# A change to a kernel

A Trainium2 kernel in raw Bass. Each change is traced through the code before it is run; then its result is given, and at the end why.

## The inputs

From the reference program:

~~~python
kernel_name = 'mk_lm_tower_d1_tok_ids512_r4_0ba816'
~~~

The reference program's inputs, by name, type and shape:

~~~text
x: int32 [8, 1024]
L0_tok_w: float32 [50257, 128]
L0_attn_Wq: float32 [128, 128]
L0_attn_Wk: float32 [128, 128]
L0_attn_Wv: float32 [128, 128]
L0_attn_Wo: float32 [128, 128]
L0_ffn_gate_w: float32 [64, 128]
L0_ffn_w1: float32 [64, 128, 64]
L0_ffn_w3: float32 [64, 128, 64]
L0_ffn_w2: float32 [64, 64, 128]
L0_ffn_sw1: float32 [128, 128]
L0_ffn_sw3: float32 [128, 128]
L0_ffn_sw2: float32 [128, 128]
~~~

## The kernel

This version passes the check below. Parts that the changes do not touch are left out, as marked.

~~~python
from contextlib import ExitStack
import concourse.bass as bass
from concourse import mybir
F32, BF16, I32, U32 = mybir.dt.float32, mybir.dt.bfloat16, mybir.dt.int32, mybir.dt.uint32
ALU = mybir.AluOpType
ACT = mybir.ActivationFunctionType
AX = mybir.AxisListType
P = 128
HEADS, HD = 8, 16
PAIRS = HEADS // 2
W = 64
EPS = 1e-5
SCALE = HD ** -0.5
MASKED = 1e30
CAP, ROUTE_SCALE = 256, 2.5
DEPTH = 4
HEAD_ROUNDS, TAIL_ROUNDS = 3, 3
GATHER, NORM1, PROJ, SCORE, VALUE, ATTN, OUTP, NORM2, GATE, ROUTE, SCATTER = range(11)
def lm_tower(nc, x, tok_w, Wq, Wk, Wv, Wo, gate_w, w1, w3, w2, sw1, sw3, sw2, out):
    BATCH, SEQ = x.shape
    E, D, H = w1.shape
    TILES = BATCH * SEQ // P
    SEQ_TILES = SEQ // P
    LOOPS = TILES // DEPTH - HEAD_ROUNDS
    EPAIRS = E // 2
    GROUPS = TILES // DEPTH
    SLOTS = E * CAP
    ROW = D + 4
    VW = 2 * HD + 1
    ZCOLS = 8 * ROW
    NO_ROW = 2 * BATCH * SEQ
    assert D == P and SEQ_TILES % 8 == 0 and 2 * H == P and E == W
    out_rows = out.rearrange("b s d -> (b s) d")
    xslots = nc.dram_tensor("xslots", [SLOTS, ROW], F32, kind="Internal").ap()
    ytok = nc.dram_tensor("ytok", [2 * BATCH * SEQ, D], F32, kind="Internal").ap()
    ctx = ExitStack()
    with ctx:
        def sb(name, shape, dt=F32):
            return ctx.enter_context(nc.sbuf_tensor(name, shape, dt))
        def sem(name):
            return ctx.enter_context(nc.semaphore(name))
        ident = sb("ident", [P, P])
        identb = sb("identb", [P, P], BF16)
        before = sb("before", [P, P], BF16)
        base = sb("base", [P, E], BF16)
        count = sb("count", [P, E], BF16)
        onesb = sb("onesb", [P, P], BF16)
        masks = sb("masks", [P, 2, 4, W], BF16)
        qscale = sb("qscale", [P, 2])
        limit_at = sb("limit_at", [P, E, 2])
# ... lines 51 to 54 left out
        neghalf = sb("neghalf", [P, 2])
        epscol = sb("epscol", [P, 2])
        zeros = sb("zeros", [P, ZCOLS])
        raw = sb("raw", [P, 4, P])
        wo_perm = sb("wo_perm", [P, P])
# ... lines 60 to 80 left out
        KT = sb("KT", [P, 2, DEPTH, W])
        QT = sb("QT", [P, 2, 2, 2, W])
        V = sb("V", [P, DEPTH, 2, PAIRS * VW])
# ... lines 84 to 92 left out
        top = sb("top", [P, 8])
        topi = sb("topi", [P, 8], U32)
        limit = sb("limit", [P, 3])
        pick = sb("pick", [P, 2, 2, E], BF16)
        rank = sb("rank", [P, 2, E])
        seat, over = sb("seat", [P, 2]), sb("over", [P, 2])
        slot = sb("slot", [P, DEPTH, 2], I32)
        xs = sb("xs", [P, DEPTH, 4, ROW])
        other = sb("other", [P, DEPTH, 4])
        row_f = sb("row_f", [P, DEPTH, 4])
        row_i = sb("row_i", [P, DEPTH, 4], I32)
        w13 = sb("w13", [P, DEPTH, 2, 2, H])
        w2s = sb("w2s", [P, DEPTH, P])
        xsT = sb("xsT", [P, 2, 4 * P])
        silu = sb("silu", [P, 2, 4, H])
        hid = sb("hid", [P, 2, 2, 2, H])
        hidT = sb("hidT", [P, 2, 2 * P])
        ys = sb("ys", [P, DEPTH, 4 * P])
        silu_sh, hid_sh = sb("silu_sh", [P, 2 * P]), sb("hid_sh", [P, 2 * P])
        wait_holder = sb("wait_holder", [P, 1])
        ysel = sb("ysel", [P, DEPTH, DEPTH, 2 * P])
        ps = ctx.enter_context(nc.psum_tensor("ps", [P, 8, 512], F32))
        def S(pair):
            return ps[:, pair, 0:2 * P]
        def PT(half):
            return ps[:, 4 + half, :]
        p_v = ps[:, 4, 0:P]
        p_xT, p_turn, p_x2T = ps[:, 6, 0:P], ps[:, 6, P:3 * P], ps[:, 6, 3 * P:4 * P]
        p_q, p_k, p_log = ps[:, 6, 0:P], ps[:, 6, P:2 * P], ps[:, 6, 2 * P:2 * P + E]
        p_wo, p_rank = ps[:, 7, 0:P], ps[:, 7, P:P + E]
        p_o = ps[:, 7, 0:2 * PAIRS * VW]
        consts_ready = sem("consts_ready")
        pool_setup = sem("pool_setup")
        dve_setup = sem("dve_setup")
        weights_in = sem("weights_in")
        ids_in = sem("ids_in")
        shared_in = sem("shared_in")
        setup_T, ids_ready, ids_T, wo_ready, act_setup = (
            sem("setup_T"), sem("ids_ready"), sem("ids_T"), sem("wo_ready"), sem("act_setup"))
        zeroed, ytok_zeroed = sem("zeroed"), sem("ytok_zeroed")
        id_picked = sem("id_picked")
        gathered = [sem(f"gathered{r}") for r in range(DEPTH)]
# ... lines 135 to 167 left out
        N_IDENT, N_POOL_SETUP, N_DVE_SETUP, N_WEIGHTS, N_ZERO = 2, 16, 16, 5, SLOTS // (P * 8)
        def place(i, u, k):
            s = DEPTH * HEAD_ROUNDS + u - k
            return DEPTH * i + s, i + s // DEPTH, s % DEPTH
        def live(t):
            return not isinstance(t, int) or 0 <= t < TILES
        def past(t, lag):
            return not isinstance(t, int) or t >= lag
        def rounds(eng, step):
            for i in range(-HEAD_ROUNDS, 0):
                for u in range(DEPTH):
                    step(i, u)
            with eng.Fori(0, LOOPS) as i:
                for u in range(DEPTH):
                    step(i, u)
            for i in range(LOOPS, LOOPS + TAIL_ROUNDS):
                for u in range(DEPTH):
                    step(i, u)
        def tile_cols(t, n=P):
            return bass.ds(t * n, n)
        def pair_rounds(eng, step, depth):
            for u in range(DEPTH):
                step(0, u)
            with eng.Fori(1, EPAIRS // DEPTH) as i:
                for u in range(DEPTH):
                    step(i, u)
            for u in range(depth - 1):
                step(EPAIRS // DEPTH, u)
        def pair_place(i, u, k):
            return DEPTH * i + (u - k), i + (u - k) // DEPTH, (u - k) % DEPTH
        def pair_live(j):
            return not isinstance(j, int) or 0 <= j < EPAIRS
        block = ctx.enter_context(nc.Block())
        @block.sync
        def _(sp):
# ... lines 203 to 207 left out
            def load_weights(j, r):
                sp.dma_start(w13[:, r, :, 0, :], w1[bass.ds(j * 2, 2)].rearrange("e d h -> d e h")).then_inc(w_in[r], 16)
                sp.dma_start(w13[:, r, :, 1, :], w3[bass.ds(j * 2, 2)].rearrange("e d h -> d e h")).then_inc(w_in[r], 16)
                sp.dma_start(w2s[:, r, :], w2[bass.ds(j * 2, 2)].rearrange("e h d -> (e h) d")).then_inc(w_in[r], 16)
            def load_slots(j, r):
                sp.dma_start(xs[:, r, :, :].rearrange("p (e i) f -> p e (i f)", e=2),
                             xslots[bass.ds(j * (2 * CAP), 2 * CAP), :].rearrange("(e p i) f -> p e (i f)", e=2, i=2)
                             ).then_inc(xs_in[r], 16)
            def step(i, u):
                t, q, r = place(i, u, NORM1)
                if live(t):
                    sp.wait_ge(gathered[r], 16 * (q + 1))
                    sp.dma_start(hres[:, tile_cols(t)], hg[:, r, :]).then_inc(res_saved[r], 16)
                t, q, r = place(i, u, GATE)
                if live(t):
                    sp.wait_ge(mix_ready, t + 3)
                    sp.dma_start(x2T_all[:, tile_cols(t)], mixT[:, r % 2, 1, :]).then_inc(x2T_saved[r % 2], 16)
                n = DEPTH * (i + HEAD_ROUNDS) + u - 1
                if isinstance(i, int) and 0 <= n < N_ZERO // 2:
                    for h in (2 * n, 2 * n + 1):
                        sp.dma_start(xslots[h * 8 * P:(h + 1) * 8 * P, :].rearrange("(p a) d -> p (a d)", p=P),
                                     zeros[:, :]).then_inc(zeroed, 16)
                n = DEPTH * (i - LOOPS) + u
                if isinstance(i, int) and 0 <= n < 8:
                    for h in (2 * n, 2 * n + 1):
                        rows = NO_ROW // 16
                        sp.dma_start(ytok[h * rows:(h + 1) * rows, :].rearrange("(p a) d -> p (a d)", p=P),
                                     zeros[:, 0:rows * D // P]).then_inc(ytok_zeroed, 16)
                if isinstance(i, int) and n == 8:
                    sp.dma_start(shared13[:, 0, :], sw1).then_inc(shared_in, 16)
                    sp.dma_start(shared13[:, 1, :], sw3).then_inc(shared_in, 16)
                    sp.dma_start(shared2[:, :], sw2).then_inc(shared_in, 16)
                    for r in range(DEPTH):
                        load_weights(r, r)
            rounds(sp, step)
            for r in range(DEPTH):
                sp.wait_ge(scattered[r], 32 * (TILES // DEPTH))
            for r in range(DEPTH):
                load_slots(r, r)
            def refill(j, r):
                if not isinstance(j, int) or j + DEPTH < EPAIRS:
                    sp.wait_ge(xsT_done, j + 1)
                    sp.wait_ge(tags_read, j + 1)
                    load_slots(j + DEPTH, r)
                if not isinstance(j, int) or 2 <= j < EPAIRS - 2:
                    sp.wait_ge(y_done, j - 1)
                    load_weights(j + 2, (r + 2) % DEPTH)
            for r in range(DEPTH):
# ... lines 256 to 261 left out
            def load_y(g, r):
                sp.dma_start(ysel[:, r, :, :],
                             ytok[bass.ds(g * (2 * DEPTH * P), 2 * DEPTH * P), :].rearrange("(n p k) d -> p n (k d)", p=P, k=2)
                             ).then_inc(y_in[r], 16)
            def store(g):
                sp.wait_ge(complete, g + 1)
                sp.dma_start(out_rows[bass.ds(g * (DEPTH * P), DEPTH * P), :].rearrange("(n p) d -> p n d", p=P),
                             hres[:, tile_cols(g, DEPTH * P)].rearrange("p (n d) -> p n d", d=D)).then_inc(stored, 16)
            for r in range(DEPTH):
                sp.wait_ge(y_out[r], 64 * (EPAIRS // DEPTH))
            for r in range(DEPTH):
                load_y(r, r)
            with sp.Fori(0, GROUPS // DEPTH - 1) as i:
                for r in range(DEPTH):
                    store(DEPTH * i + r)
                    load_y(DEPTH * (i + 1) + r, r)
            for r in range(DEPTH):
                store(GROUPS - DEPTH + r)
            sp.wait_ge(stored, 16 * GROUPS)
            sp.wait_ge(zeroed, 16 * N_ZERO)
            sp.wait_ge(ytok_zeroed, 16 * 16)
        @block.gpsimd
        def _(pool):
            done = [0]
            def link(ins):
                done[0] += 1
                ins.then_inc(pool_setup, 1)
                pool.wait_ge(pool_setup, done[0])
            link(pool.memset(ident[:, :], 0.0))
            link(pool.affine_select(out=ident[:, :], in_=ident[:, :], compare_op=ALU.not_equal, fill=1.0, base=0,
                                    pattern=[[-1, P]], channel_multiplier=1))
            assert done[0] == N_IDENT
            pool.memset(zeros[:, :], 0.0).then_inc(consts_ready, 1)
            link(pool.memset(onesb[:, :], 1.0))
            link(pool.memset(masks[:, :, :, :], 0.0))
            for half in range(2):
                rows = slice(half * W, half * W + W)
                for n, c in ((0, 2), (1, 1), (1, 2)):
                    pool.affine_select(out=masks[rows, n, c, :], in_=masks[rows, n, c, :], compare_op=ALU.is_ge,
                                       fill=MASKED, base=-1, pattern=[[1, W]], channel_multiplier=-1)
                for n, c in ((0, 0), (0, 3), (1, 0), (1, 3)):
                    ins = pool.affine_select(out=masks[rows, n, c, :], in_=masks[rows, n, c, :], compare_op=ALU.is_ge,
                                             fill=MASKED, base=0, pattern=[[-1, W]], channel_multiplier=1)
                link(ins)
            pool.wait_ge(id_picked, DEPTH)
            for r in range(DEPTH):
                pool.indirect_dma_start(out=hg[:, r, :], out_offset=None, in_=tok_w[:, :],
                                        in_offset=bass.IndirectOffsetOnAxis(ap=row_id[:, r:r + 1], axis=0)
                                        ).then_inc(gathered[r], 16)
            link(pool.memset(masks[:, 0, 1, :], MASKED))
            link(pool.affine_select(out=before[:, :], in_=onesb[:, :], compare_op=ALU.is_ge, fill=0.0, base=-1,
                                    pattern=[[1, P]], channel_multiplier=-1))
            link(pool.iota(expert_noi[:, :], pattern=[[1, E]], base=0, channel_multiplier=0))
            link(pool.iota(tagsi[:, :], pattern=[[2 * P, TILES]], base=-NO_ROW, channel_multiplier=2))
            link(pool.memset(neghalf[:, :], -0.5))
            link(pool.memset(epscol[:, :], EPS))
            link(pool.memset(limit[:, :], 0.0))
            link(pool.memset(count[:, :], 0.0))
# ... lines 320 to 322 left out
            def step(i, u):
                t, q, r = place(i, u, GATHER)
                if live(t) and past(t, DEPTH):
                    pool.wait_ge(id_picked, t + 1)
                    pool.wait_ge(xn_ready, t - DEPTH + 1)
                    pool.wait_ge(res_saved[r], 16 * q)
                t, q, r = place(i, u, SCATTER)
                if live(t):
                    pool.wait_ge(slot_ready, t + 1)
                    if isinstance(t, int) and t == 0:
                        pool.wait_ge(zeroed, 16 * N_ZERO)
                a, _, ar = place(i, u, NORM1)
                b, _, _ = place(i, u, NORM2)
                if live(a) or live(b):
# ... lines 337 to 339 left out
                    if live(b):
                        pool.wait_ge(aggr2, b + 1)
                    pool.tensor_tensor(rs[:, ar % 2, 0, lo:hi], mv[:, ar % 2, lo:hi, 1], epscol[:, lo:hi],
                                       ALU.add).then_inc(var_ready, 1)
                    pool.wait_ge(var_ready, a + 1)
                    pool.tensor_tensor(rs[:, ar % 2, 1, lo:hi], rs[:, ar % 2, 0, lo:hi], neghalf[:, lo:hi],
                                       ALU.pow).then_inc(rstd, 1)
                t, q, r = place(i, u, SCATTER)
                if live(t):
                    pool.wait_ge(rank_done, t + 1)
                    pool.tensor_tensor(count[:, :], count[:, :], pick[:, r % 2, 0, :], ALU.add).then_inc(counted_first, 1)
                    pool.wait_ge(counted_first, t + 1)
                    pool.tensor_tensor(count[:, :], count[:, :], pick[:, r % 2, 1, :], ALU.add).then_inc(counted, 1)
                t, q, r = place(i, u, GATHER)
                if live(t) and past(t, DEPTH):
                    pool.indirect_dma_start(out=hg[:, r, :], out_offset=None, in_=tok_w[:, :],
                                            in_offset=bass.IndirectOffsetOnAxis(ap=row_id[:, r:r + 1], axis=0)
                                            ).then_inc(gathered[r], 16)
                t, q, r = place(i, u, SCATTER)
                if live(t):
                    for k in range(2):
                        pool.indirect_dma_start(out=xslots[:, :],
                                                out_offset=bass.IndirectOffsetOnAxis(ap=slot[:, r, k:k + 1], axis=0),
                                                in_=x2[:, r, :], in_offset=None, bounds_check=SLOTS - 1,
                                                oob_is_err=False).then_inc(scattered[r], 16)
            rounds(pool, step)
            pool.wait_ge(ytok_zeroed, 16 * 16)
            pool.engine_nop().then_inc(held, 1)
            with pool.Fori(0, EPAIRS // DEPTH) as i:
                for r in range(DEPTH):
                    j = DEPTH * i + r
                    pool.wait_ge(held, j + 1)
                    pool.wait_ge(row_ready, j + 1)
                    pool.wait_ge(y_ready, 2 * (j + 1))
                    pool.tensor_tensor(wait_holder[:, :], neghalf[:, 0:1], epscol[:, 0:1], ALU.add).then_inc(held, 1)
                    for n in range(4):
                        pool.indirect_dma_start(out=ytok[:, :],
                                                out_offset=bass.IndirectOffsetOnAxis(ap=row_i[:, r, n:n + 1], axis=0),
                                                in_=ys[:, r, n * P:(n + 1) * P], in_offset=None, bounds_check=NO_ROW - 1,
                                                oob_is_err=False).then_inc(y_out[r], 16)
        @block.tensor
        def _(pe):
            pe.wait_ge(pool_setup, N_IDENT)
            pe.wait_ge(ids_ready, 1)
            pe.transpose(ps[:, 3, 0:TILES], ids_f[:, :], ident[0:TILES, 0:TILES]).then_inc(ids_T, 1)
            pe.wait_ge(weights_in, 16 * N_WEIGHTS)
# ... lines 386 to 393 left out
            def score(i, u, half):
                t, q, r = place(i, u, SCORE)
                if not live(t):
                    return
                pe.wait_ge(qk_ready, t + 1)
                c = 4 * W
                if r == 0:
                    start = (t % SEQ_TILES == 0) if isinstance(t, int) else (i & 1)
                    c = 4 * W - start * (4 * W)
                pairs = (2 * half, 2 * half + 1)
                for pair in pairs:
                    pe.matmul(S(pair), identb[:, :], masks[:, :, :, :].rearrange("p n w k -> p (n w k)")[:, bass.ds(c, 4 * W)], start=True, stop=False)
                for blk in range(2):
                    last = r if blk else (r - 1) % DEPTH
                    for pair in pairs:
                        rows = slice(32 * pair, 32 * pair + 32)
                        keys = KT[rows, :, :, :].rearrange("p f t k -> p (f t) k")[:, r:DEPTH + last + 1:DEPTH + last - r, :]
                        mm = pe.matmul(S(pair)[:, blk * P:(blk + 1) * P],
                                       QT[rows, r % 2, blk, :, :].rearrange("p a q -> p (a q)"), keys,
                                       start=False, stop=(blk == 1))
                mm.then_inc(s_done[half], 1)
            def turn_probs(t, r, half):
                pe.wait_ge(p_ready[half], t + 1)
                if past(t, 1):
                    pe.wait_ge(pT_ready[half], t)
                for n in range(4):
                    mm = pe.transpose(PT(half)[:, n * P:(n + 1) * P], prob[:, r % 2, half, n * P:(n + 1) * P], ident[:, :])
                mm.then_inc(pT_done[half], 1)
# ... lines 422 to 484 left out
                    if live(h):
                        pe.wait_ge(rank_read, h + 1)
                    pe.wait_ge(v_ready, e + 1)
                    for half in range(2):
                        pe.wait_ge(pT_ready[half], e + 1)
                        for n in range(2):
                            for blk in range(2):
                                pair = 2 * half + n
                                o0 = (blk * PAIRS + pair) * VW
                                k0 = (2 * n + blk) * P
                                mm = pe.matmul(p_o[:, o0:o0 + VW], probT[:, half, k0:k0 + P],
                                               V[:, er, blk, pair * VW:(pair + 1) * VW], start=True, stop=True)
                    mm.then_inc(o_done, 1)
            rounds(pe, step)
            pe.wait_ge(attn_ready, TILES)
            pe.wait_ge(shared_in, 48)
            for b in range(2):
                pe.wait_ge(x2T_saved[b], 16 * (TILES // 2))
            def pair_step(i, u):
                j, q, r = pair_place(i, u, 0)
                if pair_live(j):
                    pe.wait_ge(xs_in[r], 16 * (q + 1))
                    if past(j, 2):
                        pe.wait_ge(xsT_ready, j - 1)
                    for s in range(4):
                        mm = pe.transpose(ps[:, r % 2, s * P:(s + 1) * P], xs[:, r, s, 0:D], ident[:, :])
                    mm.then_inc(xsT_done, 1)
                j, q, r = pair_place(i, u, 1)
                if pair_live(j):
                    pe.wait_ge(sh_hid_ready, j + 1)
                    for n in range(2):
                        mm = pe.matmul(ps[:, 7, n * P:(n + 1) * P], hid_sh[:, n * P:(n + 1) * P], shared2[:, :],
                                       start=True, stop=True)
                    mm.then_inc(sh_done, 1)
                    pe.wait_ge(w_in[r], 48 * (q + 1))
                    pe.wait_ge(xsT_ready, j + 1)
                    if past(j, 2):
                        pe.wait_ge(hid_ready, j - 1)
                    for s in range(4):
                        mm = pe.matmul(ps[:, 2 + r % 2, s * P:(s + 1) * P], xsT[:, r % 2, s * P:(s + 1) * P],
                                       w13[:, r, s // 2, :, :], start=True, stop=True)
                    mm.then_inc(up_done, 1)
                j, q, r = pair_place(i, u, 0)
                if pair_live(j):
                    if past(j, 1):
                        pe.wait_ge(sh_added, j)
                    for n in range(2):
                        mm = pe.matmul(ps[:, 7, n * 2 * P:(n + 1) * 2 * P], shared13[:, n, :], x2T_all[:, tile_cols(j, 2 * P)],
                                       start=True, stop=True)
                    mm.then_inc(sh_up_done, 1)
                j, q, r = pair_place(i, u, 2)
                if pair_live(j):
                    pe.wait_ge(hid_ready, j + 1)
                    if past(j, 1):
                        pe.wait_ge(hidT_ready, j)
                    for n in range(2):
                        mm = pe.transpose(ps[:, 4, n * P:(n + 1) * P],
                                          hid[:, r % 2, n, :, :].rearrange("p e h -> p (e h)"), ident[:, :])
                    mm.then_inc(hidT_done, 1)
                j, q, r = pair_place(i, u, 3)
                if pair_live(j):
                    pe.wait_ge(hidT_ready, j + 1)
                    if past(j, 1):
                        pe.wait_ge(y_ready, 2 * j)
                    for n in range(2):
                        for e in range(2):
                            rows = slice(e * H, (e + 1) * H)
                            c = (r % 2) * 2 * P + n * P
                            mm = pe.matmul(ps[:, 5 + e, c:c + P], hidT[rows, r % 2, n * P:(n + 1) * P],
                                           w2s[rows, r, :], start=True, stop=True)
                    mm.then_inc(y_done, 1)
            pair_rounds(pe, pair_step, 4)
        @block.vector
        def _(dve):
            done = [0]
            def mark(ins):
                done[0] += 1
                ins.then_inc(dve_setup, 1)
            def link(ins):
                mark(ins)
                dve.wait_ge(dve_setup, done[0])
            dve.wait_ge(ids_in, 16)
            dve.tensor_copy(ids_f[:, :], ids_i[:, :]).then_inc(ids_ready, 1)
            dve.wait_ge(ids_T, 1)
            mark(dve.tensor_copy(idsT[:, :], ps[:, 3, 0:TILES]))
            dve.tensor_copy(row_id[:, :], ps[:, 3, 0:DEPTH]).then_inc(id_picked, DEPTH)
            dve.wait_ge(weights_in, 16 * N_WEIGHTS)
            dve.tensor_copy(wo_perm[:, :].rearrange("o (a b d) -> o a b d", a=2, b=PAIRS),
                            raw[:, 3, :].rearrange("o (b a d) -> o a b d", a=2, b=PAIRS)).then_inc(wo_ready, 1)
            mark(dve.memset(V[:, :, :, :], 1.0))
            mark(dve.memset(KT[:, :, :, :], 0.0))
# ... lines 576 to 592 left out
            def row_low(t, r, half):
                if live(t):
                    dve.wait_ge(s_done[half], t + 1)
                    scores = ps[:, 2 * half:2 * half + 2, 0:2 * P].rearrange("p n (b k) -> p n b k", b=2)
                    dve.tensor_reduce(low[:, r % 2, 2 * half:2 * half + 2, :], scores, AX.X, ALU.min
                                      ).then_inc(low_ready[half], 1)
            def step(i, u):
# ... lines 600 to 605 left out
                ab = ar % 2
                if live(gt) and past(gt, DEPTH):
                    dve.wait_ge(gathered[gr], 16 * gq)
                    dve.tensor_copy(row_id[:, gr:gr + 1], idsT[:, bass.ds(gt, 1)]).then_inc(id_picked, 1)
                if live(at):
                    dve.wait_ge(gathered[ar], 16 * (aq + 1))
# ... lines 612 to 636 left out
                if live(et):
# ... lines 638 to 640 left out
                    for a in range(2):
                        rows = slice(a * W, (a + 1) * W)
                        ins = dve.tensor_tensor(
                            attn[rows, er % 2, :, a * W:(a + 1) * W].rearrange("p b (g d) -> p b g d", d=HD),
                            o[rows, :, :, a * HD:(a + 1) * HD],
                            rr[rows].unsqueeze(3).to_broadcast([W, 2, PAIRS, HD]), ALU.mult)
                    ins.then_inc(attn_ready, 1)
                if live(t):
# ... lines 649 to 691 left out
                    dve.wait_ge(over_ready, h + 1)
                    dve.scalar_tensor_tensor(slot[:, hr, :], over[:, :], float(2 * SLOTS), seat[:, :], ALU.mult,
                                             ALU.add).then_inc(slot_ready, 1)
                row_low(st, sr, 1)
            rounds(dve, step)
            dve.wait_ge(top_saved, TILES)
            dve.reciprocal(best_all[:, :], top_all[:, :]).then_inc(gains, 1)
            dve.wait_ge(gains, 1)
            best = best_all[:, :].rearrange("p (t k) -> p t k", k=2)
            dve.scalar_tensor_tensor(sum_all[:, :], best[:, :, 0], -1e-20, best[:, :, 1], ALU.add, ALU.add).then_inc(gains, 1)
            dve.wait_ge(gains, 2)
            dve.reciprocal(inv_all[:, :], sum_all[:, :]).then_inc(gains, 1)
            dve.wait_ge(gains, 3)
            dve.scalar_tensor_tensor(gain_all[:, :].rearrange("p (t k) -> p t k", k=2), best, ROUTE_SCALE,
                                     inv_all[:, :].unsqueeze(2).to_broadcast([P, TILES, 2]), ALU.mult, ALU.mult
                                     ).then_inc(gains, 1)
            dve.wait_ge(gains, 4)
            limit_at_flat = limit_at[:, :, :].rearrange("p e i -> p (e i)")
            def pair_step(i, u):
                j, q, r = pair_place(i, u, 0)
                if pair_live(j):
                    dve.wait_ge(xs_in[r], 16 * (q + 1))
                    dve.tensor_tensor(other[:, r, :], xs[:, r, :, D + 1], limit_at_flat[:, tile_cols(j, 4)],
                                      ALU.not_equal).then_inc(other_ready, 1)
                j, q, r = pair_place(i, u, 1)
                if pair_live(j):
                    dve.wait_ge(sh_done, j + 1)
                    dve.tensor_tensor(hres[:, tile_cols(j, 2 * P)], ps[:, 7, 0:2 * P], hres[:, tile_cols(j, 2 * P)],
                                      ALU.add).then_inc(sh_added, 1)
                j, q, r = pair_place(i, u, 0)
                if pair_live(j):
                    dve.wait_ge(other_ready, j + 1)
                    dve.scalar_tensor_tensor(row_f[:, r, :], other[:, r, :], float(NO_ROW), xs[:, r, :, D], ALU.add,
                                             ALU.add).then_inc(tags_read, 1)
                j, q, r = pair_place(i, u, 1)
                if pair_live(j):
                    b = r % 2
                    up = ps[:, 2 + b, :].rearrange("p (s a h) -> p s a h", s=4, a=2)
                    dve.wait_ge(silu_ready, j + 1)
                    if past(j, 2):
                        dve.wait_ge(hidT_done, j - 1)
                    dve.tensor_tensor(hid[:, b, :, :, :].rearrange("p n e h -> p e n h"),
                                      up[:, :, 1, :].rearrange("p (e n) h -> p e n h", e=2),
                                      silu[:, b, :, :].rearrange("p (e n) h -> p e n h", e=2),
                                      ALU.mult).then_inc(hid_ready, 1)
                j, q, r = pair_place(i, u, 0)
                if pair_live(j):
                    dve.wait_ge(sh_silu_ready, j + 1)
                    dve.tensor_tensor(hid_sh[:, :], ps[:, 7, 2 * P:4 * P], silu_sh[:, :], ALU.mult).then_inc(sh_hid_ready, 1)
                j, q, r = pair_place(i, u, 3)
                if pair_live(j):
                    dve.wait_ge(tags_read, j + 1)
                    if past(j, DEPTH):
                        dve.wait_ge(y_out[r], 64 * q)
                    dve.tensor_copy(row_i[:, r, :], row_f[:, r, :]).then_inc(row_ready, 1)
                    dve.wait_ge(y_done, j + 1)
                    dve.tensor_copy(ys[:, r, 0:2 * P], ps[:, 5, (r % 2) * 2 * P:(r % 2 + 1) * 2 * P]).then_inc(y_ready, 1)
            pair_rounds(dve, pair_step, 4)
            dve.wait_ge(sh_added, EPAIRS)
            with dve.Fori(0, GROUPS // DEPTH) as i:
                for r in range(DEPTH):
                    g = DEPTH * i + r
                    dve.wait_ge(y_in[r], 16 * (i + 1))
                    for k in range(2):
                        if k:
                            dve.wait_ge(first_added, g + 1)
                        for n in range(DEPTH):
                            t = DEPTH * g + n
                            ins = dve.scalar_tensor_tensor(hres[:, tile_cols(t)], ysel[:, r, n, k * P:(k + 1) * P],
                                                           gain_all[:, bass.ds(2 * t + k, 1)], hres[:, tile_cols(t)],
                                                           ALU.mult, ALU.add)
                        ins.then_inc(complete if k else first_added, 1)
        @block.scalar
        def _(act):
            act.wait_ge(setup_T, 1)
            for n, wT in enumerate((WqT, WkT, WvT)):
                ins = act.copy(wT[:, :], ps[:, 0, n * P:(n + 1) * P])
            ins.then_inc(act_setup, 1)
            act.wait_ge(dve_setup, N_DVE_SETUP)
            def exps(t, r, half):
                if live(t):
                    act.wait_ge(low_ready[half], t + 1)
                    for n in range(2):
                        pair = 2 * half + n
                        for blk in range(2):
                            k0 = (2 * n + blk) * P
                            ins = act.activation(prob[:, r % 2, half, k0:k0 + P], S(pair)[:, blk * P:(blk + 1) * P], ACT.Exp,
                                                 bias=low[:, r % 2, pair, blk:blk + 1], scale=-1.0)
                    ins.then_inc(p_ready[half], 1)
            def copy_pT(i, u, half):
                t, q, r = place(i, u, VALUE)
                if live(t):
                    act.wait_ge(pT_done[half], t + 1)
                    if past(t, 1):
                        act.wait_ge(o_done, t)
                    act.copy(probT[:, half, :], PT(half)).then_inc(pT_ready[half], 1)
            def step(i, u):
# ... lines 789 to 809 left out
                if live(f) or live(g):
                    ins = None
                    if live(f):
                        for a in range(2):
                            rows = slice(a * W, (a + 1) * W)
                            ins = act.copy(mixT[rows, fr % 2, 0, :].rearrange("p (b q) -> p b q", b=2),
                                           p_turn[rows].rearrange("p (b a q) -> p b a q", b=2, a=2)[:, :, a, :])
                    if live(g):
                        ins = act.copy(mixT[:, fr % 2, 1, :], p_x2T)
# ... lines 819 to 827 left out
                    act.wait_ge(qk_done, c + 1)
                    if past(c, 2):
                        act.wait_ge(s_done[1], c - 1)
                    for a in range(2):
                        act.activation(QT[:, cr % 2, :, a, :], p_q.rearrange("p (b q) -> p b q", b=2), ACT.Identity,
                                       scale=qscale[:, a:a + 1])
                    act.copy(KT[:, :, cr, :], p_k.rearrange("p (f k) -> p f k", f=2)).then_inc(qk_ready, 1)
                if live(g):
                    act.activation(elog[:, gr % 2, :], p_log, ACT.Exp, scale=-1.0).then_inc(elog_ready, 1)
                if live(c):
                    act.wait_ge(v_done, c + 1)
                    if past(c, DEPTH - 1):
                        act.wait_ge(o_done, c - DEPTH + 2)
                    for rows, r, blk in ((slice(0, P), cr, 1), (slice(0, W), cr, 0), (slice(W, P), (cr + 1) % DEPTH, 0)):
                        ins = act.copy(V[rows, r, blk, :].rearrange("p (g c) -> p g c", c=VW)[:, :, 0:2 * HD],
                                       p_v[rows].rearrange("p (g c) -> p g c", c=2 * HD))
                    ins.then_inc(v_ready, 1)
                exps(d, dr, 1)
            rounds(act, step)
            def pair_step(i, u):
                j, q, r = pair_place(i, u, 0)
                if pair_live(j):
                    act.wait_ge(xsT_done, j + 1)
                    if past(j, 2):
                        act.wait_ge(up_done, j - 1)
                    act.copy(xsT[:, r % 2, :], ps[:, r % 2, :]).then_inc(xsT_ready, 1)
                j, q, r = pair_place(i, u, 1)
                if pair_live(j):
                    act.wait_ge(up_done, j + 1)
                    if past(j, 2):
                        act.wait_ge(hid_ready, j - 1)
                    act.activation(silu[:, r % 2, :, :],
                                   ps[:, 2 + r % 2, :].rearrange("p (s a h) -> p s a h", s=4, a=2)[:, :, 0, :],
                                   ACT.Silu).then_inc(silu_ready, 1)
                j, q, r = pair_place(i, u, 0)
                if pair_live(j):
                    act.wait_ge(sh_up_done, j + 1)
                    if past(j, 1):
                        act.wait_ge(sh_hid_ready, j)
                    act.activation(silu_sh[:, :], ps[:, 7, 0:2 * P], ACT.Silu).then_inc(sh_silu_ready, 1)
                j, q, r = pair_place(i, u, 2)
                if pair_live(j):
                    act.wait_ge(hidT_done, j + 1)
                    if past(j, 2):
                        act.wait_ge(y_done, j - 1)
                    act.copy(hidT[:, r % 2, :], ps[:, 4, 0:2 * P]).then_inc(hidT_ready, 1)
                j, q, r = pair_place(i, u, 3)
                if pair_live(j):
                    act.wait_ge(y_done, j + 1)
                    if past(j, DEPTH):
                        act.wait_ge(y_out[r], 64 * q)
                    act.copy(ys[:, r, 2 * P:4 * P], ps[:, 6, (r % 2) * 2 * P:(r % 2 + 1) * 2 * P]).then_inc(y_ready, 1)
            pair_rounds(act, pair_step, 4)
_INS = ['x', 'L0_tok_w', 'L0_attn_Wq', 'L0_attn_Wk', 'L0_attn_Wv', 'L0_attn_Wo', 'L0_ffn_gate_w', 'L0_ffn_w1',
        'L0_ffn_w3', 'L0_ffn_w2', 'L0_ffn_sw1', 'L0_ffn_sw3', 'L0_ffn_sw2']
_OUTS = [((8, 1024, 128), 'float32')]
def kernel(**inputs):
    import numpy as _np
    import concourse.bacc as _bacc
    from concourse import mybir as _mybir
    from concourse.bass_utils import run_bass_kernel_spmd as _run
    nc = _bacc.Bacc("TRN2", target_bir_lowering=False, num_devices=1)
    arrays, args = {}, []
    for name in _INS:
        a = _np.ascontiguousarray(inputs[name])
        arrays[f"in_{name}_dram"] = a
        args.append(nc.dram_tensor(f"in_{name}_dram", a.shape, _mybir.dt.from_np(a.dtype), kind="ExternalInput").ap())
    for i, (shape, dtype) in enumerate(_OUTS):
        dt = _mybir.dt.from_np(_np.dtype(dtype))
        args.append(nc.dram_tensor(f"out_{i}_dram", shape, dt, kind="ExternalOutput").ap())
    lm_tower(nc, *args)
    r = _run(nc, [arrays], core_ids=[0])
    return r.results[0]["out_0_dram"]
~~~

## The check

Each version is built for the chip and then run in the instruction-level simulator with its race detector on. The run must end, and the outputs must be finite and agree with the reference within bounds. A version can fail by a data race, a semaphore race, a deadlock, NaN or inf, wrong values, a read of memory that it has not written, or a refusal by the build. The simulator fills memory that was never written with NaN and refuses most reads of bytes that still belong to an earlier tile.

## Change 1, to the kernel above

~~~diff
--- before.py
+++ after.py
@@ -16,6 +16,8 @@
 DEPTH = 4
 HEAD_ROUNDS, TAIL_ROUNDS = 3, 3
 GATHER, NORM1, PROJ, SCORE, VALUE, ATTN, OUTP, NORM2, GATE, ROUTE, SCATTER = range(11)
+LOAD, UP, TURN, DOWN = range(4)
+SHARED = 2
 def lm_tower(nc, x, tok_w, Wq, Wk, Wv, Wo, gate_w, w1, w3, w2, sw1, sw3, sw2, out):
     BATCH, SEQ = x.shape
     E, D, H = w1.shape
@@ -27,8 +29,10 @@
     SLOTS = E * CAP
     ROW = D + 4
     VW = 2 * HD + 1
+    NO_ROW = 2 * BATCH * SEQ
+    ZERO_ROUNDS = LOOPS + TAIL_ROUNDS
+    YROWS = NO_ROW // ZERO_ROUNDS
     ZCOLS = 8 * ROW
-    NO_ROW = 2 * BATCH * SEQ
     assert D == P and SEQ_TILES % 8 == 0 and 2 * H == P and E == W
     out_rows = out.rearrange("b s d -> (b s) d")
     xslots = nc.dram_tensor("xslots", [SLOTS, ROW], F32, kind="Internal").ap()
@@ -109,7 +113,7 @@
         hidT = sb("hidT", [P, 2, 2 * P])
         ys = sb("ys", [P, DEPTH, 4 * P])
         silu_sh, hid_sh = sb("silu_sh", [P, 2 * P]), sb("hid_sh", [P, 2 * P])
-        wait_holder = sb("wait_holder", [P, 1])
+        wait_holder, warm = sb("wait_holder", [P, 1]), sb("warm", [P, 1])
         ysel = sb("ysel", [P, DEPTH, DEPTH, 2 * P])
         ps = ctx.enter_context(nc.psum_tensor("ps", [P, 8, 512], F32))
         def S(pair):
@@ -227,13 +231,10 @@
                     for h in (2 * n, 2 * n + 1):
                         sp.dma_start(xslots[h * 8 * P:(h + 1) * 8 * P, :].rearrange("(p a) d -> p (a d)", p=P),
                                      zeros[:, :]).then_inc(zeroed, 16)
-                n = DEPTH * (i - LOOPS) + u
-                if isinstance(i, int) and 0 <= n < 8:
-                    for h in (2 * n, 2 * n + 1):
-                        rows = NO_ROW // 16
-                        sp.dma_start(ytok[h * rows:(h + 1) * rows, :].rearrange("(p a) d -> p (a d)", p=P),
-                                     zeros[:, 0:rows * D // P]).then_inc(ytok_zeroed, 16)
-                if isinstance(i, int) and n == 8:
+                if u == 0 and not (isinstance(i, int) and i < 0):
+                    sp.dma_start(ytok[bass.ds(i * YROWS, YROWS), :].rearrange("(p a) d -> p (a d)", p=P),
+                                 zeros[:, 0:YROWS * D // P]).then_inc(ytok_zeroed, 16)
+                if isinstance(i, int) and i == -1 and u == DEPTH - 1:
                     sp.dma_start(shared13[:, 0, :], sw1).then_inc(shared_in, 16)
                     sp.dma_start(shared13[:, 1, :], sw3).then_inc(shared_in, 16)
                     sp.dma_start(shared2[:, :], sw2).then_inc(shared_in, 16)
@@ -279,7 +280,7 @@
                 store(GROUPS - DEPTH + r)
             sp.wait_ge(stored, 16 * GROUPS)
             sp.wait_ge(zeroed, 16 * N_ZERO)
-            sp.wait_ge(ytok_zeroed, 16 * 16)
+            sp.wait_ge(ytok_zeroed, 16 * ZERO_ROUNDS)
         @block.gpsimd
         def _(pool):
             done = [0]
@@ -363,7 +364,7 @@
                                                 in_=x2[:, r, :], in_offset=None, bounds_check=SLOTS - 1,
                                                 oob_is_err=False).then_inc(scattered[r], 16)
             rounds(pool, step)
-            pool.wait_ge(ytok_zeroed, 16 * 16)
+            pool.wait_ge(ytok_zeroed, 16 * ZERO_ROUNDS)
             pool.engine_nop().then_inc(held, 1)
             with pool.Fori(0, EPAIRS // DEPTH) as i:
                 for r in range(DEPTH):
@@ -501,7 +502,7 @@
             for b in range(2):
                 pe.wait_ge(x2T_saved[b], 16 * (TILES // 2))
             def pair_step(i, u):
-                j, q, r = pair_place(i, u, 0)
+                j, q, r = pair_place(i, u, LOAD)
                 if pair_live(j):
                     pe.wait_ge(xs_in[r], 16 * (q + 1))
                     if past(j, 2):
@@ -509,7 +510,7 @@
                     for s in range(4):
                         mm = pe.transpose(ps[:, r % 2, s * P:(s + 1) * P], xs[:, r, s, 0:D], ident[:, :])
                     mm.then_inc(xsT_done, 1)
-                j, q, r = pair_place(i, u, 1)
+                j, q, r = pair_place(i, u, SHARED + 1)
                 if pair_live(j):
                     pe.wait_ge(sh_hid_ready, j + 1)
                     for n in range(2):
@@ -524,7 +525,7 @@
                         mm = pe.matmul(ps[:, 2 + r % 2, s * P:(s + 1) * P], xsT[:, r % 2, s * P:(s + 1) * P],
                                        w13[:, r, s // 2, :, :], start=True, stop=True)
                     mm.then_inc(up_done, 1)
-                j, q, r = pair_place(i, u, 0)
+                j, q, r = pair_place(i, u, SHARED)
                 if pair_live(j):
                     if past(j, 1):
                         pe.wait_ge(sh_added, j)
@@ -532,7 +533,7 @@
                         mm = pe.matmul(ps[:, 7, n * 2 * P:(n + 1) * 2 * P], shared13[:, n, :], x2T_all[:, tile_cols(j, 2 * P)],
                                        start=True, stop=True)
                     mm.then_inc(sh_up_done, 1)
-                j, q, r = pair_place(i, u, 2)
+                j, q, r = pair_place(i, u, TURN)
                 if pair_live(j):
                     pe.wait_ge(hid_ready, j + 1)
                     if past(j, 1):
@@ -541,7 +542,7 @@
                         mm = pe.transpose(ps[:, 4, n * P:(n + 1) * P],
                                           hid[:, r % 2, n, :, :].rearrange("p e h -> p (e h)"), ident[:, :])
                     mm.then_inc(hidT_done, 1)
-                j, q, r = pair_place(i, u, 3)
+                j, q, r = pair_place(i, u, DOWN)
                 if pair_live(j):
                     pe.wait_ge(hidT_ready, j + 1)
                     if past(j, 1):
@@ -553,7 +554,7 @@
                             mm = pe.matmul(ps[:, 5 + e, c:c + P], hidT[rows, r % 2, n * P:(n + 1) * P],
                                            w2s[rows, r, :], start=True, stop=True)
                     mm.then_inc(y_done, 1)
-            pair_rounds(pe, pair_step, 4)
+            pair_rounds(pe, pair_step, SHARED + 2)
         @block.vector
         def _(dve):
             done = [0]
@@ -708,22 +709,22 @@
             dve.wait_ge(gains, 4)
             limit_at_flat = limit_at[:, :, :].rearrange("p e i -> p (e i)")
             def pair_step(i, u):
-                j, q, r = pair_place(i, u, 0)
+                j, q, r = pair_place(i, u, LOAD)
                 if pair_live(j):
                     dve.wait_ge(xs_in[r], 16 * (q + 1))
                     dve.tensor_tensor(other[:, r, :], xs[:, r, :, D + 1], limit_at_flat[:, tile_cols(j, 4)],
                                       ALU.not_equal).then_inc(other_ready, 1)
-                j, q, r = pair_place(i, u, 1)
+                j, q, r = pair_place(i, u, SHARED + 1)
                 if pair_live(j):
                     dve.wait_ge(sh_done, j + 1)
                     dve.tensor_tensor(hres[:, tile_cols(j, 2 * P)], ps[:, 7, 0:2 * P], hres[:, tile_cols(j, 2 * P)],
                                       ALU.add).then_inc(sh_added, 1)
-                j, q, r = pair_place(i, u, 0)
+                j, q, r = pair_place(i, u, LOAD)
                 if pair_live(j):
                     dve.wait_ge(other_ready, j + 1)
                     dve.scalar_tensor_tensor(row_f[:, r, :], other[:, r, :], float(NO_ROW), xs[:, r, :, D], ALU.add,
                                              ALU.add).then_inc(tags_read, 1)
-                j, q, r = pair_place(i, u, 1)
+                j, q, r = pair_place(i, u, UP)
                 if pair_live(j):
                     b = r % 2
                     up = ps[:, 2 + b, :].rearrange("p (s a h) -> p s a h", s=4, a=2)
@@ -734,11 +735,11 @@
                                       up[:, :, 1, :].rearrange("p (e n) h -> p e n h", e=2),
                                       silu[:, b, :, :].rearrange("p (e n) h -> p e n h", e=2),
                                       ALU.mult).then_inc(hid_ready, 1)
-                j, q, r = pair_place(i, u, 0)
+                j, q, r = pair_place(i, u, SHARED)
                 if pair_live(j):
                     dve.wait_ge(sh_silu_ready, j + 1)
                     dve.tensor_tensor(hid_sh[:, :], ps[:, 7, 2 * P:4 * P], silu_sh[:, :], ALU.mult).then_inc(sh_hid_ready, 1)
-                j, q, r = pair_place(i, u, 3)
+                j, q, r = pair_place(i, u, DOWN)
                 if pair_live(j):
                     dve.wait_ge(tags_read, j + 1)
                     if past(j, DEPTH):
@@ -746,7 +747,7 @@
                     dve.tensor_copy(row_i[:, r, :], row_f[:, r, :]).then_inc(row_ready, 1)
                     dve.wait_ge(y_done, j + 1)
                     dve.tensor_copy(ys[:, r, 0:2 * P], ps[:, 5, (r % 2) * 2 * P:(r % 2 + 1) * 2 * P]).then_inc(y_ready, 1)
-            pair_rounds(dve, pair_step, 4)
+            pair_rounds(dve, pair_step, SHARED + 2)
             dve.wait_ge(sh_added, EPAIRS)
             with dve.Fori(0, GROUPS // DEPTH) as i:
                 for r in range(DEPTH):
@@ -844,14 +845,15 @@
                     ins.then_inc(v_ready, 1)
                 exps(d, dr, 1)
             rounds(act, step)
+            act.activation(warm[:, :], epscol[:, 0:1], ACT.Silu)
             def pair_step(i, u):
-                j, q, r = pair_place(i, u, 0)
+                j, q, r = pair_place(i, u, LOAD)
                 if pair_live(j):
                     act.wait_ge(xsT_done, j + 1)
                     if past(j, 2):
                         act.wait_ge(up_done, j - 1)
                     act.copy(xsT[:, r % 2, :], ps[:, r % 2, :]).then_inc(xsT_ready, 1)
-                j, q, r = pair_place(i, u, 1)
+                j, q, r = pair_place(i, u, UP)
                 if pair_live(j):
                     act.wait_ge(up_done, j + 1)
                     if past(j, 2):
@@ -859,25 +861,25 @@
                     act.activation(silu[:, r % 2, :, :],
                                    ps[:, 2 + r % 2, :].rearrange("p (s a h) -> p s a h", s=4, a=2)[:, :, 0, :],
                                    ACT.Silu).then_inc(silu_ready, 1)
-                j, q, r = pair_place(i, u, 0)
+                j, q, r = pair_place(i, u, SHARED)
                 if pair_live(j):
                     act.wait_ge(sh_up_done, j + 1)
                     if past(j, 1):
                         act.wait_ge(sh_hid_ready, j)
                     act.activation(silu_sh[:, :], ps[:, 7, 0:2 * P], ACT.Silu).then_inc(sh_silu_ready, 1)
-                j, q, r = pair_place(i, u, 2)
+                j, q, r = pair_place(i, u, TURN)
                 if pair_live(j):
                     act.wait_ge(hidT_done, j + 1)
                     if past(j, 2):
                         act.wait_ge(y_done, j - 1)
                     act.copy(hidT[:, r % 2, :], ps[:, 4, 0:2 * P]).then_inc(hidT_ready, 1)
-                j, q, r = pair_place(i, u, 3)
+                j, q, r = pair_place(i, u, DOWN)
                 if pair_live(j):
                     act.wait_ge(y_done, j + 1)
                     if past(j, DEPTH):
                         act.wait_ge(y_out[r], 64 * q)
                     act.copy(ys[:, r, 2 * P:4 * P], ps[:, 6, (r % 2) * 2 * P:(r % 2 + 1) * 2 * P]).then_inc(y_ready, 1)
-            pair_rounds(act, pair_step, 4)
+            pair_rounds(act, pair_step, SHARED + 2)
 _INS = ['x', 'L0_tok_w', 'L0_attn_Wq', 'L0_attn_Wk', 'L0_attn_Wv', 'L0_attn_Wo', 'L0_ffn_gate_w', 'L0_ffn_w1',
         'L0_ffn_w3', 'L0_ffn_w2', 'L0_ffn_sw1', 'L0_ffn_sw3', 'L0_ffn_sw2']
 _OUTS = [((8, 1024, 128), 'float32')]
~~~

### Trace

1. The diff in order:
- New names `LOAD, UP, TURN, DOWN = range(4)` and `SHARED = 2`.
- `NO_ROW` moves up; `ZERO_ROUNDS = LOOPS + TAIL_ROUNDS` and `YROWS` are added.
- A new SBUF tensor `warm` [P, 1].
- SP: zeroing of `ytok` goes from 16 DMAs in the tail to one per round from round 0 on; the `shared13`, `shared2` and first weight loads move to `i == -1, u == DEPTH - 1`.
- SP and Pool: the `ytok_zeroed` totals become `16 * ZERO_ROUNDS`.
- PE: the pair stages become LOAD, SHARED + 1, SHARED, TURN, DOWN, with depth `SHARED + 2`.
- DVE: LOAD, SHARED + 1, LOAD, UP, SHARED, DOWN.
- ACT: a `warm` activation with Silu after `rounds`; then LOAD, UP, SHARED, TURN, DOWN.

2. Constants. The output is (8, 1024, 128), so `TILES` = 64, `LOOPS` = 16 - 3 = 13, `ZERO_ROUNDS` = 16, `NO_ROW` = 16384 and `YROWS` = 1024. `EPAIRS` = 32 from `E == W` = 64. `LOOPS` and `TAIL_ROUNDS` are both defined before `ZERO_ROUNDS`.

3. Does the `ytok` zeroing cover all rows? Round i = 0 writes rows 0..1023, i = 6 writes 6144..7167, and i = 15, the last tail round, writes 15360..16383. The source is `zeros[:, 0:1024]`, and `ZCOLS` = 8 * 132 = 1056, so it fits. On the `(p a) d -> p (a d)` side a = 8, and 8 * 128 = 1024 columns, so the shapes match. Sixteen DMAs add 256, the value that both waits now ask for. Several DMAs share this semaphore, but the waits take the full total, which no partial set can reach. Coverage is complete.

4. Is the zeroing ordered against the scatter to `ytok`? Pool does `pool.wait_ge(ytok_zeroed, 16 * ZERO_ROUNDS)` before `engine_nop` and the pair loop. That line orders them. The wait of SP for `zeros` itself would be in left-out lines 203 to 207; the unchanged `xslots` zeroing reads `zeros` in earlier rounds, so the new read is later than an existing one on the same queue.

5. Early weight loads. At i = -1, u = 3, SP fills `w13`, `w2s`, `shared13` and `shared2`. No printed line of the tile rounds touches these tensors; the readers are the PE pair stages behind `w_in[r]` >= 48 * (q + 1) and `shared_in` >= 48. The block runs once, since the condition requires an int i. Each `w_in[r]` still receives 48 for its first load. The refill at `j` from 2 waits `y_done`, unchanged. Nothing new overlaps in the printed code.

6. `warm`: `act.activation(warm[:, :], epscol[:, 0:1], ACT.Silu)`. `epscol` is written by Pool with `link`, which waits for completion before the rounds; Pool reads it for `var_ready`. ACT has by then waited `low_ready`, whose inputs come through the normalised tiles, so the memset lies far back in that chain, as far as the printed waits show. `warm` has no reader, and four bytes per partition do not matter for space.

7. The pair stages on PE, in program order within step s (s = 4i + u). The second block deserves a full reading. The hunk changes only `j, q, r = pair_place(i, u, SHARED + 1)`. The body under that `if` in the kernel is: `pe.wait_ge(sh_hid_ready, j + 1)`, two `shared2` matmuls with `sh_done`, then `pe.wait_ge(w_in[r], ...)`, `pe.wait_ge(xsT_ready, j + 1)`, under `past(j, 2)` also `pe.wait_ge(hid_ready, j - 1)`, the four matmuls into `ps[:, 2 + r % 2]` and `mm.then_inc(up_done, 1)`. No line between the two hunks there inserts a new `pair_place(i, u, UP)`: the first ends at old 515, the next begins at old 524, and both carry an offset of +1. So does the up projection also move to lag 3 on PE? Yes; `UP` is never used on PE.

8. PE order at step s is therefore: LOAD for s; shared down and up for s - 3; shared up for s - 2; TURN for s - 2; DOWN for s - 3. TURN for pair j waits `hid_ready` >= j + 1. What raises it is the DVE product for pair j, behind `silu_ready` >= j + 1; that comes from ACT behind `up_done` >= j + 1; that comes from the PE up matmuls of pair j, issued in step j + 3. TURN of pair j sits in step j + 2. The producer follows its own consumer on one queue.

9. Run by hand.
- Step 0: PE transposes pair 0, `xsT_done` = 1; ACT copies, `xsT_ready` = 1; DVE does `other_ready` and `tags_read` = 1.
- Step 1: PE transposes pair 1, with nothing else live (k = 3 gives j = -2, k = 2 gives j = -1). ACT copies pair 1, `xsT_ready` = 2, then at UP with j = 0 waits `up_done` >= 1 and stays. DVE does LOAD for pair 1, then UP with j = 0 waits `silu_ready` >= 1 and stays.
- Step 2: PE's LOAD of pair 2 needs `xsT_ready` >= 1, met. The k = 3 block has j = -1, not live. SHARED j = 0 runs, `sh_up_done` = 1. TURN j = 0 waits `hid_ready` >= 1, at present 0.
- PE would raise `up_done` only in step 3. PE, ACT and DVE all stand: PE on `hid_ready`, DVE on `silu_ready`, ACT on `up_done`.

10. Could another line raise `up_done`, `silu_ready` or `hid_ready`? In the printed code each has one source, in these blocks. `pair_rounds` runs u = 0..3 with int j first, so the waits are real; `pair_live(-1)` is false, so nothing releases early. The Trainium skill says that MATMULs start and complete in program order, and a semaphore wait on the queue holds what follows, so step 3 cannot overtake step 2.

11. Remaining: Pool then holds at `row_ready`, SP at the third refill or `y_out`; consequences only. Before this point, the bank-7 use of the shared path starts later than it did, behind `attn_ready` and `x2T_saved`, so it adds no new conflict. The hidden lines add no writer that a printed hunk changes.

12. Weighing: the zeroing, the early loads and `warm` all close. The cycle between PE's TURN for pair 0 and its own later up projection is certain on every schedule, and is met at step 2 of the pair phase. The run should stop there without finishing; the forecast is a deadlock.

Verdict before the run: it deadlocks (chance of passing: 3 in 100).

### Result

The version deadlocked.

~~~text
DeadlockException: Deadlock detected!
simulate(): machine quiescent with 18 timeline(s) still parked — deadlock:
  core 0 I-1002: parked on SemWait { wait: SyncWait { sync_type: semaphore, id: 199, ant_name: Some("row_ready"), wait_mode: sem_ge_reg, wait_value: None, wait_reg: Some("Pool_tmp_997") }, receive_overhead_ns: 8 }
  core 0 I-2182: parked on SemWait { wait: SyncWait { sync_type: semaphore, id: 188, ant_name: Some("hid_ready"), wait_mode: sem_ge_imm, wait_value: Some(1), wait_reg: None }, receive_overhead_ns: 29 }
  core 0 I-267: parked on SemWait { wait: SyncWait { sync_type: semaphore, id: 198, ant_name: Some("tags_read"), wait_mode: sem_ge_imm, wait_value: Some(3), wait_reg: None }, receive_overhead_ns: 0 }
  core 0 I-3423: parked on SemWait { wait: SyncWait { sync_type: semaphore, id: 187, ant_name: Some("silu_ready"), wait_mode: sem_ge_imm, wait_value: Some(1), wait_reg: None }, receive_overhead_ns: 7 }
[cut]
~~~

## Trying a fix

Steps 7 to 9 found it: the PE up projection follows SHARED + 1. I-2182 is PE at TURN (hid_ready 1), I-3423 DVE at UP (silu_ready 1), I-267 SP's refill 2 (tags_read 3), Pool at row_ready. The block needs its own UP place.

~~~diff
--- before.py
+++ after.py
@@ -518,4 +518,6 @@
                                        start=True, stop=True)
                     mm.then_inc(sh_done, 1)
+                j, q, r = pair_place(i, u, UP)
+                if pair_live(j):
                     pe.wait_ge(w_in[r], 48 * (q + 1))
                     pe.wait_ge(xsT_ready, j + 1)
~~~

PE now raises `up_done` for pair j in step j + 1, ahead of TURN in step j + 2, as ACT and DVE expect. Recounting gives shared down s - 3, up s - 1, shared up s - 2; each wait has an earlier producer, and `sh_added` still guards bank 7. Each block still runs 32 times within the three extra tail steps. The main risk is a second fault hidden by the early stop, perhaps in a left-out line. Chance of passing: 91 in 100.

The patched version passed the check.

The pass confirms that the missing `UP` place on PE was the fault, and that no second fault lay behind it in this check; the patched version was not run on a chip. The patch cures the cycle and adds no wait. The shared path keeps its lags of 2 and 3. Setting `SHARED = 0` would also bring the up projection to lag 1, but would give up that shift and need a depth of 4 kept in `pair_rounds`.

## Why change 1 failed

The rule comes from the code: on one in-order queue, a consumer must not precede its own producer, even where the dependence runs through other engines. Before the change the shared down block and the up projection both had lag 1, so one `pair_place` served both, and up came ahead of TURN at lag 2. A chip would hang too, since the semaphore waits are real (not run).

The trace in hindsight. Step 7 decided it: the hunk changes one line, and the up matmuls stay under that `if`, with no `UP` on PE. Steps 8 and 9 order the queue and hold, as does the third refill that step 11 names for SP. Steps 4 and 6 lean in part on left-out lines: the first wait of SP for `zeros`, and the chain that puts the `epscol` memset before `warm`. The patched version leaves both as they are and passed, so neither raised a fault in this check. That ACT stood at `up_done` is not in the shown part of the message.

To carry over. When a pipeline stage number changes on a block that holds two jobs, read the whole body under its `if` on every engine, and check that each job's increment is still issued before the wait that, through other engines, depends on it in the same queue.
